# A change to a kernel

A Trainium2 kernel in raw Bass. Each change is traced through the code before it is run; then its result is given, and at the end why.

## The inputs

From the reference program:

~~~python
kernel_name = 'mk_metaformer_d4_conv_nchw256_r4_406051'
~~~

The reference program's inputs, by name, type and shape:

~~~text
x: float32 [8, 64, 16, 16]
L0_conv_Wq: float32 [64, 64]
L0_conv_bq: float32 [64]
L0_conv_Wk: float32 [64, 64]
L0_conv_bk: float32 [64]
L0_conv_Wv: float32 [128, 64]
L0_conv_bv: float32 [128]
L0_conv_Wf: float32 [64, 64]
L0_conv_bf: float32 [64]
L0_conv_bn_gamma: float32 [64]
L0_conv_bn_beta: float32 [64]
L0_conv_bn_mean: float32 [64]
L0_conv_bn_var: float32 [64]
L0_ffn_router_w: float32 [8, 64]
L0_ffn_w1: float32 [8, 64, 64]
L0_ffn_b1: float32 [8, 64]
L0_ffn_w2: float32 [8, 64, 64]
L0_ffn_b2: float32 [8, 64]
L1_conv_qkv_w: float32 [192, 64]
L1_conv_qkv_b: float32 [192]
L1_conv_fc_w: float32 [4, 4]
L1_conv_fc_b: float32 [4]
L1_conv_ln_g: float32 [16]
L1_conv_ln_b: float32 [16]
L1_conv_proj_w: float32 [64, 64]
L1_conv_proj_b: float32 [64]
L1_ffn_gate_w: float32 [64, 16]
L1_ffn_gate_b: float32 [16]
L1_ffn_w1: float32 [16, 64, 128]
L1_ffn_w2: float32 [16, 64, 128]
L1_ffn_w3: float32 [16, 128, 64]
L2_conv_phi_w: float32 [24, 256]
L2_conv_phi_b: float32 [24]
L2_conv_rms_w: float32 [256]
L2_conv_alpha_pre: float32 [1]
L2_conv_alpha_post: float32 [1]
L2_conv_alpha_res: float32 [1]
L2_conv_conv_w: float32 [64, 64, 3, 3]
L2_conv_conv_b: float32 [64]
L2_ffn_router_w: float32 [8, 64]
L2_ffn_w1: float32 [8, 64, 64]
L2_ffn_b1: float32 [8, 64]
L2_ffn_w2: float32 [8, 64, 64]
L2_ffn_b2: float32 [8, 64]
L3_conv_codebook: float32 [256, 64]
L3_ffn_gate_w: float32 [64, 8]
L3_ffn_gate_b: float32 [8]
L3_ffn_W1: float32 [8, 64, 128]
L3_ffn_b1: float32 [8, 128]
L3_ffn_W2: float32 [8, 128, 64]
L3_ffn_b2: float32 [8, 64]
~~~

## The kernel

This version passes the check below. Parts that the changes do not touch are left out, as marked.

~~~python
import concourse.bass as bass
from concourse import mybir
from contextlib import ExitStack
B, C, H, W = 8, 64, 16, 16
P = 128
NT = B * H * W // P
HALF = NT // 2
NPIX = H * W
DILS = (1, 2, 4, 8)
PADX = 8
CODES = 256
EPS_C, EPS_T = 1e-6, 1e-5
MOE = [dict(E=8, D2=64, act="gelu", skip=True, norm=True, swiglu=False),
       dict(E=16, D2=128, act="silu", skip=False, norm=True, swiglu=True),
       dict(E=8, D2=64, act="gelu", skip=True, norm=True, swiglu=False),
       dict(E=8, D2=128, act="gelu", skip=False, norm=False, swiglu=False)]
PACKS = {
    "c0": [("wqkv", P, 256), ("xT", P, NT * C), ("bqkv", P, 256), ("ident", P, P), ("headmask", P, 128),
           ("headmean", P, P), ("blockmask", P, 16)],
    "c1": [("xR", P, NT * C), ("wf", P, 64), ("bf", P, 64), ("bng", P, 64), ("bnb", P, 64),
           ("bnm", P, 64), ("bnv", P, 64)],
    "r": [("rw0", P, 8), ("rw1", P, 16), ("rw2", P, 8), ("rw3", P, 8), ("gb1", P, 16), ("gb3", P, 8),
# ... lines 23 to 33 left out
STAGED = ("m0", "m1", "m2", "m3")
WSCALE = 64.0
CSCALE = 16.0
SPLIT = [("c0", "wqkv"), ("r", "rw0"), ("m0", "w1_0"), ("m0", "w2_0"), ("l1", "qkvw"), ("r", "rw1"), ("m1", "w1_1"),
         ("m1", "wu_1"), ("m1", "w2_1"), ("l2", "convw"), ("r", "rw2"), ("m2", "w1_2"), ("m2", "w2_2"), ("l2", "cbT"),
         ("r", "rw3"), ("m3", "w1_3"), ("m3", "w2_3")]
HALF_PACK = [("identh", P, P), ("rowshift", P, 3 * P), ("sel0", 16, 4 * P), ("sel1", 32, 16 * P), ("sel3", 16, 8 * P)]
def pack_columns(spec):
    at, where = 0, {}
    for name, rows, cols in spec:
        where[name] = (at, rows, cols)
        at += cols
    return where, at
def metaformer(nc: bass.Bass, dram, codebook, out):
    fp32, fp16, i32, u32 = mybir.dt.float32, mybir.dt.float16, mybir.dt.int32, mybir.dt.uint32
    ALU = mybir.AluOpType
    ACT = mybir.ActivationFunctionType
    AX = mybir.AxisListType.X
    ctx = ExitStack()
    with ctx:
        def sb(name, shape, dt=fp32):
            return ctx.enter_context(nc.sbuf_tensor(name, shape, dt))
        def sem(name):
            return ctx.enter_context(nc.semaphore(name))
# ... lines 58 to 60 left out
        for pk, spec in PACKS.items():
            where, width = pack_columns(spec)
            if pk in STAGED:
                packs[pk] = kvx_mem[:, staged_at:staged_at + width]
                staged_at += width
            else:
                packs[pk] = sb("pack_" + pk, [P, width])[:, :]
            for name, (at, rows, cols) in where.items():
# ... lines 69 to 73 left out
        WH, WL = {}, {}
        for _, name in SPLIT + [("", "mix"), ("", "projs")]:
            cols = K[name].shape[1] if name in K else 64
            WH[name] = sb(name + "_high", [P, cols], fp16)[:, :]
            WL[name] = sb(name + "_low", [P, cols], fp16)[:, :]
        res = sb("res", [P, NT, C])
        base = sb("base", [P, NT, C])
        xn = sb("xn", [P, NT, C])
        xt = sb("xt", [P, NT, 2, C], fp16)
        xs = sb("xs", [P, NT * P], fp16)
        bst = sb("bst", [P, NT, 6])
        mv = sb("mv", [P, NT, 2])
        veps = sb("veps", [P, 64])
        rstd = sb("rstd", [P, 64])
        seed = sb("seed", [P, 64], i32)
        newt = sb("newt", [P, NT])
        qkv = kvx_mem[:, 0:NT * 256].rearrange("p (t c) -> p t c", c=256)
        big = sb("big", [P, 2 * 2304])
        qC = sb("qC", [P, HALF, P])
        ms = sb("ms", [P, 32])
        kvm = sb("kvm", [P, 4, P])
        kvc = sb("kvc", [P, 4, 16])
        kvs = sb("kvs", [P, 64])
        gsum = sb("gsum", [P, 4])
        lg_mem = sb("lg_mem", [P, NT * 72])
        bdc = lg_mem[:, 0:512].rearrange("p (j b c) -> p j b c", j=4, b=16)
        bdg = lg_mem[:, 512:1024].rearrange("p (j b c) -> p j b c", j=4, b=16)
        eg = big[:, 2048:3072].rearrange("p (j n) -> p j n", j=4)
        qkg = big[:, 3072:4096].rearrange("p (j n) -> p j n", j=4)
        bns = sb("bns", [P, 64])
        wfs = sb("wfs", [P, 64])
# ... lines 105 to 148 left out
        DEPTH = 8
        HIGH_LAG, LOW_LAG, LAG = 2, 3, 5
        ring = DEPTH * 512
        g = kvx_mem[:, 0:ring].rearrange("p (a c) -> p a c", a=DEPTH)
        gw = kvx_mem[:, ring:2 * ring].rearrange("p (a c) -> p a c", a=DEPTH)
        gh = kvx_mem[:, 2 * ring:5 * ring // 2].bitcast(fp16).rearrange("p (a c) -> p a c", a=DEPTH)
        gl = kvx_mem[:, 5 * ring // 2:3 * ring].bitcast(fp16).rearrange("p (a c) -> p a c", a=DEPTH)
        u = big[:, 0:ring].rearrange("p (a c) -> p a c", a=DEPTH)
        bank = [ctx.enter_context(nc.psum_tensor(f"bank{i}", [P, 512], fp32)) for i in range(8)]
        loaded = {pk: sem("loaded_" + pk) for pk in packs}
        S = {n: sem(n) for n in (
            "vec_step src_ready high_ready low_ready halves_T chan_act chan_vec wsplit_high wsplit "
            "consts_set qkv_out qkv_in sq_ready qk_normed q_T q_chan kv_out kv_sq "
            "kvn_out heads_ready gate_out gmax_ready gexp_ready gated wf_in wf_out "
            "logits_out sub_ready exp_ready comb_ready comb_T comb_act comb_vec b2_ready "
            "h_out act_out branch_in cb_out weighted unit_high unit_low_vec unit_low_pool second_out acc_in "
            "pool_step guess_ready rstd_ready kv1_out kv1_in shift_out shift_in att_sub att_exp stk_ready mix_set mix_out pb_out pbias_in "
            "cent_ready fsq_ready proj_out "
            "pads_set stack_T stack_act xsum_ready pool_out phis_ready poolT_in co_out cz_ready "
            "ce_ready conv_out cb_sq zz_ready zc_ready dot_out dot_in idx_ready gathered vqdone stored").split()}
        block = ctx.enter_context(nc.Block())
        chunks = 4
        SPL = ["ln0", "ln1", "ln2", "stk", "fln", "ln3", "ln4", "ln5", "ln6", "ln7"]
        TRN = [x for x in SPL if x != "ln4"]
        units = [m["E"] * m["D2"] // P for m in MOE]
        first_unit = [chunks * sum(units[:m]) for m in range(4)]
        def tiles(h, i, k):
            return slice(2 * i + h, 2 * (i + k) + h - 1, 2)
        def low_on_pool(m, k):
            return MOE[m]["swiglu"] or k % 2 == 1
        def lows(m, k, pool):
            before = sum(low_on_pool(a, b) == pool for a in range(m) for b in range(chunks * units[a]))
            return before + sum(low_on_pool(m, b) == pool for b in range(k + 1))
        AFTER_MOE = ("ln2", "ln4", "ln6")
        def chunk_before(m, k, steps):
            c, left = divmod(k - LAG - steps, units[m])
            return c - 1 if left == 0 and 1 <= c < chunks and m < 3 else None
        @block.sync
        def _(sp):
            for pk in ("c0", "r", "m1", "l2", "m3"):
                sp.dma_start(packs[pk], dram[pk]).then_inc(loaded[pk], 16)
            for c in range(chunks):
                sp.wait_ge(S["acc_in"], 3 * chunks + c + 1)
                t = slice(4 * c, 4 * c + 4)
                sp.dma_start(out[:, t, :], res[:, t, :]).then_inc(S["stored"], 16)
            sp.wait_ge(S["stored"], 16 * chunks)
        @block.gpsimd
        def _(pool):
            nc.gpsimd.memset(ones[:, :], 1.0).then_inc(S["consts_set"], 1)
            nc.gpsimd.memset(zrow[:, :], 0.0).then_inc(S["consts_set"], 1)
            for n, (pk, name) in enumerate(SPLIT):
                pool.wait_ge(loaded[pk], 16)
                nc.gpsimd.tensor_scalar(K[name], K[name], WSCALE, 1.0, ALU.mult, ALU.mult)\
                    .then_inc(S["wsplit_high"], 1)
                pool.wait_ge(S["wsplit_high"], 2 * n + 1)
                nc.gpsimd.tensor_copy(WH[name], K[name]).then_inc(S["wsplit_high"], 1)
                pool.wait_ge(S["wsplit_high"], 2 * n + 2)
                nc.gpsimd.tensor_tensor(WL[name], K[name], WH[name], ALU.subtract).then_inc(S["wsplit"], 1)
            steps = [0]
            def pseq(ins):
                steps[0] += 1
                ins.then_inc(S["pool_step"], 1)
                pool.wait_ge(S["pool_step"], steps[0])
            def newton(m, c):
                t = slice(4 * c, 4 * c + 4)
                y, x, w = rstd[:, t], veps[:, t], newt[:, t]
                pool.wait_ge(S["guess_ready"], 3 * m + c + 1)
                for i in range(3):
                    pseq(nc.gpsimd.tensor_tensor(w, y, y, ALU.mult))
                    pseq(nc.gpsimd.tensor_tensor(w, w, x, ALU.mult))
                    pseq(nc.gpsimd.tensor_scalar(w, w, -0.5, 1.5, ALU.mult, ALU.add))
                    last = nc.gpsimd.tensor_tensor(y, y, w, ALU.mult)
                    if i < 2:
                        pseq(last)
                last.then_inc(S["rstd_ready"], 1)
            def unit_lows(m):
                for k in range(chunks * units[m] + LAG + 1):
                    c = chunk_before(m, k, 1)
                    if c is not None:
                        newton(m, c)
                    if k < chunks * units[m] and low_on_pool(m, k):
                        n = first_unit[m] + k
                        pool.wait_ge(S["unit_high"], n + 1)
                        nc.gpsimd.tensor_tensor(gl[:, n % DEPTH, :], gw[:, n % DEPTH, :], gh[:, n % DEPTH, :],
                                                ALU.subtract).then_inc(S["unit_low_pool"], 1)
            unit_lows(0)
            pool.wait_ge(S["second_out"], chunks * units[0])
            for x in (0, PADX + NT):
                nc.gpsimd.memset(kvx[:, :, x:x + PADX, :, :].rearrange("p r x a c -> p r (x a c)"), 0.0)\
                    .then_inc(S["pads_set"], 1)
            unit_lows(1)
            unit_lows(2)
            for x in range(NT):
                pool.wait_ge(S["idx_ready"], x + 1)
                nc.gpsimd.indirect_dma_start(
                    out=zq[:, x, :], out_offset=None, in_=codebook,
                    in_offset=bass.IndirectOffsetOnAxis(ap=ix8[:, x, 0:1], axis=0)).then_inc(S["gathered"], 16)
            unit_lows(3)
        @block.scalar
        def _(act):
            for pk in ("c1", "half", "m0", "l1", "m2"):
                act.dma_start(packs[pk], dram[pk]).then_inc(loaded[pk], 16)
            def high(name, c, src=xn):
                act.wait_ge(S["src_ready"], chunks * SPL.index(name) + c + 1)
                nc.scalar.activation(xt[:, 4 * c:4 * c + 4, 0, :], src[:, 4 * c:4 * c + 4, :], ACT.Copy)\
                    .then_inc(S["high_ready"], 1)
            def split(name):
                src = {"stk": stk, "fln": fx}.get(name, xn)
                for c in range(3 if name in AFTER_MOE else 0, chunks):
                    high(name, c, src)
                if name in TRN:
                    act.wait_ge(S["halves_T"], 2 * TRN.index(name) + 1)
                    nc.scalar.activation(xs[:, 0:1024], bank[6][:, :].bitcast(fp16), ACT.Copy)\
                        .then_inc(S["chan_act"], 1)
            def moe(m):
                cfg = MOE[m]
                E = cfg["E"]
                act.wait_ge(S["sub_ready"], m + 1)
                nc.scalar.activation(rp[:, :, 0:E], rl[:, :, 0:E], ACT.Exp).then_inc(S["exp_ready"], 1)
                act.wait_ge(S["comb_T"], 2 * m + 1)
                nc.scalar.activation(cT[0:2 * E, 0:1024], bank[4][0:2 * E, :].bitcast(fp16), ACT.Copy)\
                    .then_inc(S["comb_act"], 1)
                N = chunks * units[m]
                for k in range(N + LAG + 1):
                    n = first_unit[m] + k
                    c = chunk_before(m, k, 4)
                    if c is not None:
                        high(f"ln{2 * m + 2}", c)
                    if k < N:
                        act.wait_ge(S["h_out"], n + 1)
                        if n >= DEPTH:
                            act.wait_ge(S["second_out"], n - DEPTH + 1)
                        if cfg["swiglu"]:
                            nc.scalar.activation(g[:, n % DEPTH, :], bank[k % 2][:, :], ACT.Silu, scale=1 / WSCALE)\
                                .then_inc(S["act_out"], 1)
                        else:
                            nc.scalar.activation(g[:, n % DEPTH, :], bank[k % 4][:, :], ACT.Gelu,
                                                 bias=K[f"b1_{m}"][:, k % units[m]:k % units[m] + 1],
                                                 scale=1 / WSCALE).then_inc(S["act_out"], 1)
                    if HIGH_LAG <= k < N + HIGH_LAG:
                        n -= HIGH_LAG
                        act.wait_ge(S["weighted"], n + 1)
                        nc.scalar.activation(gh[:, n % DEPTH, :], gw[:, n % DEPTH, :], ACT.Copy)\
# ... lines 292 to 310 left out
            for n in range(8):
                i, r = n // 2, 2 * (n % 2)
                act.wait_ge(S["shift_out"], n + 1)
                for kv in range(2):
                    nc.scalar.activation(kvx[:, r, PADX:PADX + NT, kv, 16 * i:16 * i + 16],
                                         bank[n][:, :].rearrange("p (x a c) -> p x a c", a=2, c=16)[:, :, kv, :],
                                         ACT.Copy).then_inc(S["shift_in"], 1)
            act.wait_ge(S["att_sub"], 1)
            nc.scalar.activation(le[:, :, :, :, :], lg[:, :, :, :, :], ACT.Exp, scale=8 ** -0.5)\
                .then_inc(S["att_exp"], 1)
            split("stk")
            act.wait_ge(S["cent_ready"], 1)
# ... lines 323 to 347 left out
        def _(dve):
            V = nc.vector
            steps = [0]
            def seq(ins):
                steps[0] += 1
                ins.then_inc(S["vec_step"], 1)
                dve.wait_ge(S["vec_step"], steps[0])
            def bc(ap, n):
                return ap.unsqueeze(len(ap.shape)).broadcast_to(list(ap.shape) + [n])
            def row(ap, n):
                return ap.unsqueeze(1).broadcast_to([ap.shape[0], n] + list(ap.shape[1:]))
            def guess(dst, src, n):
                bits = seed[:, 0:n]
                seq(V.tensor_scalar(bits, src.bitcast(i32), 1, None, ALU.arith_shift_right))
                return V.tensor_scalar(dst.bitcast(i32), bits, -1.0, float(0x5F3759DF), ALU.mult, ALU.add)
            def rsqrt(dst, src, n):
                seq(guess(dst, src, n))
                bits = seed[:, 0:n]
                tmp = bits.bitcast(fp32)
                for _ in range(3):
                    seq(V.scalar_tensor_tensor(tmp, dst, -0.5, dst, ALU.mult, ALU.mult))
                    seq(V.tensor_tensor(tmp, tmp, src, ALU.mult))
                    seq(V.scalar_tensor_tensor(dst, tmp, 1.5, dst, ALU.add, ALU.mult))
            def low(name, c, src=xn):
                t = slice(4 * c, 4 * c + 4)
                dve.wait_ge(S["high_ready"], chunks * SPL.index(name) + c + 1)
                V.tensor_tensor(xt[:, t, 1, :], src[:, t, :], xt[:, t, 0, :], ALU.subtract)\
                    .then_inc(S["low_ready"], 1)
            def split(name):
                src = {"stk": stk, "fln": fx}.get(name, xn)
                for c in range(3 if name in AFTER_MOE else 0, chunks):
                    low(name, c, src)
                if name in TRN:
                    dve.wait_ge(S["halves_T"], 2 * TRN.index(name) + 2)
                    V.tensor_copy(xs[:, 1024:2048], bank[7][:, :].bitcast(fp16)).then_inc(S["chan_vec"], 1)
            def stats(src, x0, x1, eps):
                for x in range(x0, x1):
                    last = V.bn_stats(bst[:, x, :], src[:, x, :])
                seq(last)
                for x in range(x0, x1):
                    last = V.bn_aggr(mv[:, x, :], bst[:, x, :])
                seq(last)
                seq(V.tensor_scalar_add(veps[:, x0:x1], mv[:, x0:x1, 1], eps))
            def normed(src, x0, x1):
                seq(V.tensor_tensor(xn[:, x0:x1, :], src[:, x0:x1, :], bc(mv[:, x0:x1, 0], C), ALU.subtract))
                for x in range(x0, x1, 4):
                    V.tensor_tensor(xn[:, x:x + 4, :], xn[:, x:x + 4, :], bc(rstd[:, x:x + 4], C), ALU.mult)\
                        .then_inc(S["src_ready"], 1)
            def ln(s, src, eps):
                x0 = 12 if f"ln{s}" in AFTER_MOE else 0
                stats(src, x0, NT, eps)
                rsqrt(rstd[:, x0:NT], veps[:, x0:NT], NT - x0)
                normed(src, x0, NT)
                dve.wait_ge(S["src_ready"], chunks * SPL.index(f"ln{s}") + chunks)
                split(f"ln{s}")
            def routing(m):
                cfg = MOE[m]
                E = cfg["E"]
                L, Pb, Kk, O1, O2 = (a[:, :, 0:E] for a in (rl, rp, rk, o1, o2))
                mxl, sm, m1, m2, r1, den = (a[:, :] for a in rm)
                rank = row(K["rank8" if E == 8 else "rank16"], NT)
                dve.wait_ge(S["logits_out"], m + 1)
                src = bank[5][:, 0:NT * E].rearrange("p (t e) -> p t e", e=E)
                if f"gb{m}" in K:
                    seq(V.scalar_tensor_tensor(L, src, 1 / WSCALE, row(K[f"gb{m}"], NT), ALU.mult, ALU.add))
                else:
                    seq(V.tensor_scalar_mul(L, src, 1 / WSCALE))
                seq(V.tensor_reduce(mxl, L, AX, ALU.max))
                V.tensor_tensor(L, L, bc(mxl, E), ALU.subtract).then_inc(S["sub_ready"], 1)
                if cfg["skip"]:
                    V.tensor_tensor(base[:, :, :], res[:, :, :], xn[:, :, :], ALU.add)
                dve.wait_ge(S["exp_ready"], m + 1)
                seq(V.tensor_reduce(sm, Pb, AX, ALU.add))
# ... lines 421 to 450 left out
            def moe(m):
                cfg = MOE[m]
                routing(m)
                U = units[m]
                N = chunks * U
                for k in range(N + LAG + 1):
                    n = first_unit[m] + k
                    if k < N:
                        dve.wait_ge(S["act_out"], n + 1)
                        src = g[:, n % DEPTH, :]
                        if cfg["swiglu"]:
                            V.tensor_tensor(u[:, n % DEPTH, :], src, bank[2 + k % 2][:, :], ALU.mult)\
                                .then_inc(S["branch_in"], 1)
                            dve.wait_ge(S["branch_in"], k + 1)
                            src = u[:, n % DEPTH, :]
                        dve.wait_ge(S["cb_out"], n + 1)
                        V.tensor_tensor(gw[:, n % DEPTH, :], src, bank[4 + k % 2][:, :], ALU.mult)\
                            .then_inc(S["weighted"], 1)
                    if LOW_LAG <= k < N + LOW_LAG and not low_on_pool(m, k - LOW_LAG):
                        n -= LOW_LAG
                        dve.wait_ge(S["unit_high"], n + 1)
                        V.tensor_tensor(gl[:, n % DEPTH, :], gw[:, n % DEPTH, :], gh[:, n % DEPTH, :],
                                        ALU.subtract).then_inc(S["unit_low_vec"], 1)
                    c = chunk_before(m, k, 3)
                    if c is not None:
                        dve.wait_ge(S["rstd_ready"], 3 * m + c + 1)
                        normed(res, 4 * c, 4 * c + 4)
                    c = chunk_before(m, k, 4)
                    if c is not None:
                        low(f"ln{2 * m + 2}", c)
                    if k > LAG and (k - LAG) % U == 0:
                        c = (k - LAG) // U - 1
                        dve.wait_ge(S["second_out"], first_unit[m] + U * (c + 1))
                        src = base if cfg["skip"] else res
                        t = slice(4 * c, 4 * c + 4)
                        acc = bank[6 + c % 2][:, 0:256].rearrange("p (t c) -> p t c", c=C)
                        V.scalar_tensor_tensor(res[:, t, :], acc, 1 / (WSCALE * CSCALE), src[:, t, :],
                                               ALU.mult, ALU.add).then_inc(S["acc_in"], 1)
                        if c < 3 and m < 3:
                            dve.wait_ge(S["acc_in"], m * chunks + c + 1)
                            stats(res, 4 * c, 4 * c + 4, EPS_C)
                            guess(rstd[:, t], veps[:, t], 4).then_inc(S["guess_ready"], 1)
                dve.wait_ge(S["acc_in"], (m + 1) * chunks)
            dve.wait_ge(loaded["c0"], 16)
            ln(0, K["xT"].rearrange("p (t c) -> p t c", c=C), EPS_C)
            dve.wait_ge(loaded["c1"], 16)
            seq(V.tensor_scalar_add(small[:, :], K["bnv"], 1e-5))
            rsqrt(bns[:, :], small[:, :], 64)
            seq(V.tensor_tensor(bns[:, :], bns[:, :], K["bng"], ALU.mult))
            V.tensor_tensor(wfs[:, :], K["wf"], bns[:, :], ALU.mult)
            seq(V.tensor_tensor(bfs[:, :], K["bf"], K["bnm"], ALU.subtract))
            seq(V.tensor_tensor(bfs[:, :], bfs[:, :], bns[:, :], ALU.mult))
            V.tensor_tensor(bfs[:, :], bfs[:, :], K["bnb"], ALU.add).then_inc(S["wf_in"], 1)
            for n in range(8):
                dve.wait_ge(S["qkv_out"], n + 1)
                V.scalar_tensor_tensor(qkv[:, 2 * n:2 * n + 2, :],
                                       bank[n % 4][:, :].rearrange("p (t c) -> p t c", c=256), 1 / WSCALE,
                                       row(K["bqkv"], 2), ALU.mult, ALU.add).then_inc(S["qkv_in"], 1)
            dve.wait_ge(S["sq_ready"], 1)
            seq(V.tensor_reduce(veps[:, 0:32], big[:, 0:2048].rearrange("p (t c) -> p t c", c=64), AX, ALU.add))
            seq(V.tensor_scalar(veps[:, 0:32], veps[:, 0:32], 1.0 / 64, 1e-8, ALU.mult, ALU.add))
            rsqrt(ms[:, :], veps[:, 0:32], 32)
            qk = qkv[:, :, 0:P].rearrange("p t (a c) -> p t a c", a=2)
            rq = ms[:, :].rearrange("p (t a) -> p t a", a=2)
# ... lines 515 to 523 left out
            dve.wait_ge(S["kvn_out"], 1)
            seq(V.tensor_scalar_add(veps[:, :], bank[5][:, 0:64], 1e-8))
            rsqrt(kvs[:, :], veps[:, :], 64)
            seq(V.tensor_tensor(flat, flat, kvs[:, :], ALU.mult))
            seq(V.tensor_reduce(gsum[:, :], kvc[:, :, 8:16], AX, ALU.add))
# ... lines 529 to 533 left out
            for j in range(2):
                last = V.tensor_reduce(small[:, 2 * j:2 * j + 2],
                                       bank[2 + j][:, :].rearrange("p (a c) -> p a c", c=NPIX), AX, ALU.max)
            seq(last)
            V.tensor_scalar_mul(small[:, 4:8], small[:, 0:4], -1.0 / 128).then_inc(S["gmax_ready"], 1)
            dve.wait_ge(S["gexp_ready"], 4)
# ... lines 540 to 546 left out
            for h in range(2):
                q = slice(64 * h, 64 * h + 64)
                for j in range(2):
                    last = V.scalar_tensor_tensor(res[q, 8 * j:8 * j + 8, :],
                                                  bank[2 * h + j][q, :].rearrange("p (t c) -> p t c", c=C), 0.0,
                                                  xR[q, 8 * j:8 * j + 8, :], ALU.max, ALU.add)
            seq(last)
            dve.wait_ge(loaded["r"], 16)
            ln(1, res, EPS_T)
            moe(0)
            ln(2, res, EPS_C)
            dve.wait_ge(loaded["l1"], 16)
            seq(V.tensor_tensor(mix[:, :].rearrange("p (t c) -> p t c", c=16),
                                K["fcmask"].rearrange("p (t c) -> p t c", c=16), bc(K["fcrep"], 16), ALU.mult))
            for h in range(2):
                q = slice(64 * h, 64 * h + 64)
                V.tensor_tensor(mix[q, :], mix[q, :], K["ident"][q, 64 * h:64 * h + 64], ALU.add)
            seq(V.tensor_scalar_mul(projs[:, :], K["projw"], K["lng"]))
            for name, a in (("mix", mix[:, :]), ("projs", projs[:, :])):
                seq(V.tensor_scalar_mul(WH[name], a, WSCALE))
                V.scalar_tensor_tensor(WL[name], a, WSCALE, WH[name], ALU.mult, ALU.subtract)\
                    .then_inc(S["mix_set"], 1)
            for n in range(8):
                t = slice(2 * n, 2 * n + 2)
                dve.wait_ge(S["kv1_out"], n + 1)
                src = bank[n % 4][:, 0:384].rearrange("p (t c) -> p t c", c=192)
                V.scalar_tensor_tensor(q1[:, t, :], src[:, :, 0:64], 1 / WSCALE, row(K["qkvb"][:, 0:64], 2),
                                       ALU.mult, ALU.add)
                V.scalar_tensor_tensor(kvx[:, 1, PADX + 2 * n:PADX + 2 * n + 2, :, :].rearrange("p t a c -> p t (a c)"),
                                       src[:, :, 64:192], 1 / WSCALE, row(K["qkvb"][:, 64:192], 2), ALU.mult, ALU.add)\
                    .then_inc(S["kv1_in"], 1)
            dve.wait_ge(S["kv1_in"], 8)
            dve.wait_ge(S["pb_out"], 1)
            V.tensor_tensor(pbias[:, :], bank[4][:, 0:64], K["projb"], ALU.add).then_inc(S["pbias_in"], 1)
            dve.wait_ge(S["pads_set"], 2)
            for r in (1, 0, 2):
                for i, d in enumerate(DILS):
                    if r != 1:
                        dve.wait_ge(S["shift_in"], 2 * (2 * i + r // 2) + 2)
                    pr = big[:, 2304 * (i % 2):2304 * (i % 2) + 768].rearrange("p (x s c) -> p x s c", s=3, c=16)
                    for s in range(3):
                        x0 = PADX + (s - 1) * d
                        last = V.tensor_tensor(pr[:, :, s, :], q1[:, :, 16 * i:16 * i + 16],
                                               kvx[:, r, x0:x0 + NT, 0, 16 * i:16 * i + 16], ALU.mult)
                    seq(last)
                    for hd in range(2):
                        V.tensor_reduce(lg[:, :, i, hd, 3 * r:3 * r + 3], pr[:, :, :, 8 * hd:8 * hd + 8], AX, ALU.add)
# ... lines 594 to 596 left out
            seq(V.tensor_reduce(lm[:, :], lg3, AX, ALU.max))
            V.tensor_tensor(lg3, lg3, bc(lm[:, :], 9), ALU.subtract).then_inc(S["att_sub"], 1)
            dve.wait_ge(S["att_exp"], 1)
            seq(V.tensor_reduce(ls[:, :], le3, AX, ALU.add))
            seq(V.reciprocal(ls[:, :], ls[:, :]))
            for i, d in enumerate(DILS):
                pv = big[:, 2304 * (i % 2):2304 * (i % 2) + 2304].rearrange("p (x c t) -> p x c t", c=16, t=9)
                for t in range(9):
                    r, s = t // 3, t % 3
                    x0 = PADX + (s - 1) * d
                    last = V.tensor_tensor(
                        pv[:, :, :, t].rearrange("p x (h c) -> p x h c", h=2), bc(le[:, :, i, :, t], 8),
                        kvx[:, r, x0:x0 + NT, 1, 16 * i:16 * i + 16].rearrange("p x (h c) -> p x h c", h=2),
                        ALU.mult)
                seq(last)
                seq(V.tensor_reduce(stk[:, :, 16 * i:16 * i + 16], pv, AX, ALU.add))
            s3 = stk[:, :, :].rearrange("p x (g c) -> p (x g) c", c=8)
            for c in range(chunks):
                q = slice(32 * c, 32 * c + 32)
                V.tensor_tensor(s3[:, q, :], s3[:, q, :], bc(ls[:, q], 8), ALU.mult).then_inc(S["src_ready"], 1)
            dve.wait_ge(S["src_ready"], chunks * SPL.index("stk") + chunks)
            split("stk")
            V.tensor_tensor(base[:, :, :], res[:, :, :], row(pbias[:, :], NT), ALU.add).then_inc(S["stk_ready"], 1)
            dve.wait_ge(S["mix_out"], 1)
            for h in range(2):
                last = V.scalar_tensor_tensor(fx[:, 8 * h:8 * h + 8, :],
                                              bank[h][:, :].rearrange("p (x c) -> p x c", c=C), 1 / WSCALE,
                                              row(K["fcb"], 8), ALU.mult, ALU.add)
            seq(last)
            f3 = fx[:, :, :].rearrange("p x (t c) -> p (x t) c", c=16)
            seq(V.tensor_reduce(small[:, :], f3, AX, ALU.add))
            seq(V.tensor_scalar_mul(small[:, :], small[:, :], 1.0 / 16))
            V.tensor_tensor(f3, f3, bc(small[:, :], 16), ALU.subtract).then_inc(S["cent_ready"], 1)
            dve.wait_ge(S["fsq_ready"], 1)
            seq(V.tensor_reduce(veps[:, :], fq[:, :, :].rearrange("p x (t c) -> p (x t) c", c=16), AX, ALU.add))
            seq(V.tensor_scalar(veps[:, :], veps[:, :], 1.0 / 16, 1e-5, ALU.mult, ALU.add))
            rsqrt(rstd[:, :], veps[:, :], 64)
            for c in range(chunks):
                q = slice(16 * c, 16 * c + 16)
                V.tensor_tensor(f3[:, q, :], f3[:, q, :], bc(rstd[:, q], 16), ALU.mult).then_inc(S["src_ready"], 1)
            dve.wait_ge(S["src_ready"], chunks * SPL.index("fln") + chunks)
            split("fln")
            dve.wait_ge(S["proj_out"], 1)
            for h in range(2):
                t = slice(8 * h, 8 * h + 8)
                last = V.scalar_tensor_tensor(res[:, t, :], bank[h][:, :].rearrange("p (x c) -> p x c", c=C),
                                              1 / WSCALE, base[:, t, :], ALU.mult, ALU.add)
            seq(last)
            ln(3, res, EPS_T)
            moe(1)
            ln(4, res, EPS_C)
            V.tensor_reduce(xsum[:, :], xn[:, :, :].rearrange("p x c -> p c x"), AX, ALU.add).then_inc(S["xsum_ready"], 1)
            dve.wait_ge(loaded["l2"], 16)
# ... lines 650 to 665 left out
            M = hx[:, 8:24].rearrange("p (a b) -> p a b", b=4)
            MT = hx[:, 8:24].rearrange("p (a b) -> p b a", b=4)
# ... lines 668 to 676 left out
            seq(V.tensor_scalar_mul(cbs[:, :], K["convb"], sc[:, 3:4]))
            seq(V.scalar_tensor_tensor(base[:, :, :], xn[:, :, :], sc[:, 4:5], res[:, :, :], ALU.mult, ALU.add))
            seq(V.tensor_tensor(base[:, :, :], base[:, :, :], row(cbs[:, :], NT), ALU.add))
            for h in range(2):
                dve.wait_ge(S["conv_out"], h + 1)
                last = V.scalar_tensor_tensor(res[:, 8 * h:8 * h + 8, :],
                                              bank[h][:, :].rearrange("p (x c) -> p x c", c=C), sc[:, 5:6],
                                              base[:, 8 * h:8 * h + 8, :], ALU.mult, ALU.add)
            seq(last)
            ln(5, res, EPS_T)
            moe(2)
            ln(6, res, EPS_C)
            dve.wait_ge(S["wsplit"], len(SPLIT))
            V.tensor_tensor(cb2, K["cbT"], K["cbT"], ALU.mult).then_inc(S["cb_sq"], 1)
# ... lines 691 to 706 left out
            seq(V.tensor_tensor(zq[:, :, :], zq[:, :, :], xn[:, :, :], ALU.add))
            seq(V.tensor_tensor(res[:, :, :], res[:, :, :], zq[:, :, :], ALU.add))
            dve.wait_ge(S["vec_step"], steps[0])
            ln(7, res, EPS_T)
            moe(3)
        @block.tensor
        def _(pe):
            T = nc.tensor
            ident = K["ident"]
            def transposed(name):
                for j in range(2):
                    if name in AFTER_MOE:
                        pe.wait_ge(S["acc_in"], chunks * AFTER_MOE.index(name) + 3 + j)
                    for x in range(8):
                        if x % 4 == 0:
                            pe.wait_ge(S["low_ready"], chunks * SPL.index(name) + 2 * j + x // 4 + 1)
                        mm = T.transpose(bank[6 + j][:, :].bitcast(fp16)[:, P * x:P * x + P],
                                         xt[:, 8 * j + x, :, :].rearrange("p a c -> p (a c)"), K["identh"])
                    mm.then_inc(S["halves_T"], 1)
            def chan_ready(name):
                pe.wait_ge(S["chan_act"], TRN.index(name) + 1)
                pe.wait_ge(S["chan_vec"], TRN.index(name) + 1)
            def project(dst, x, name):
                T.matmul(dst, xs[:, P * x:P * x + P], WH[name], start=True, stop=False)
                return T.matmul(dst, xs[:, P * x:P * x + P], WL[name], start=False, stop=True)
            def split_weights(name):
                pe.wait_ge(S["wsplit"], [b for _, b in SPLIT].index(name) + 1)
            def moe(m):
                cfg = MOE[m]
                E, U = cfg["E"], units[m]
                sel = K["sel1" if m == 1 else "sel3" if m == 3 else "sel0"]
                N = chunks * U
                n0 = first_unit[m]
                ahead = 0 if cfg["swiglu"] else 1
                def first(k):
                    n, c, un = n0 + k, k // U, k % U
# ... lines 743 to 753 left out
                def spread(k):
                    n, c, un = n0 + k, k // U, k % U
                    if k >= 2:
                        pe.wait_ge(S["weighted"], n - 1)
                    T.matmul(bank[4 + k % 2][:, :], sel[:, P * un:P * un + P], cT[0:2 * E, 512 * c:512 * c + 512],
                             start=True, stop=True).then_inc(S["cb_out"], 1)
                def second(k):
                    n, c, un = n0 + k, k // U, k % U
                    out_bank = bank[6 + c % 2]
                    if un == 0:
                        if m * chunks + c >= 2:
                            pe.wait_ge(S["acc_in"], m * chunks + c - 1)
                        if not cfg["swiglu"]:
                            for t in range(4):
# ... lines 768 to 772 left out
                    for part, a in ((gh, 0), (gl, 1)):
                        if a == 1:
                            on_pool = low_on_pool(m, k)
                            pe.wait_ge(S["unit_low_pool" if on_pool else "unit_low_vec"], lows(m, k, on_pool))
                        for t in range(4):
                            for b, w in ((0, WH), (1, WL)):
# ... lines 779 to 858 left out
            transposed("ln2")
            pe.wait_ge(S["mix_set"], 2)
            T.matmul(bank[4][:, 0:64], K["lnb"][0:64, :], K["projw"][0:64, :], start=True, stop=True)\
                .then_inc(S["pb_out"], 1)
            chan_ready("ln2")
            split_weights("qkvw")
            for n in range(8):
                if n >= 4:
                    pe.wait_ge(S["kv1_in"], n - 3)
                for e in range(2):
                    mm = project(bank[n % 4][:, 192 * e:192 * e + 192], 2 * n + e, "qkvw")
                mm.then_inc(S["kv1_out"], 1)
            pe.wait_ge(S["kv1_in"], 8)
            pe.wait_ge(S["pbias_in"], 1)
            for n in range(8):
                i = n // 2
                mm = T.matmul(bank[n][:, :], K["shift"][:, P * n:P * n + P],
                              kvx[:, 1, PADX:PADX + NT, :, 16 * i:16 * i + 16], start=True, stop=True)
                mm.then_inc(S["shift_out"], 1)
            for name, weight, done in (("stk", "mix", "mix_out"), ("fln", "projs", "proj_out")):
                transposed(name)
# ... lines 880 to 884 left out
            moe(1)
            pe.wait_ge(S["low_ready"], chunks * SPL.index("ln4") + chunks)
            for x in range(NT):
                if x >= 4:
# ... lines 889 to 932 left out
def kernel(**inputs):
# ... lines 934 to 976 left out
    parts["lng"] = np.tile(v["L1_conv_ln_g"], 8)[:, None]
    parts["lnb"] = np.broadcast_to(np.tile(v["L1_conv_ln_b"], 8)[:, None], (P, P))
# ... lines 979 to 993 left out
    for name, E, per, size in (("sel0", 8, 2, 1.0), ("sel1", 16, 1, 1 / WSCALE), ("sel3", 8, 1, 1.0)):
        expert = np.arange(E // per * P) // (P // per)
        parts[name] = (np.tile(np.arange(E), 2)[:, None] == expert[None, :]) * size
    def pack(spec, dtype):
        where, width = pack_columns(spec)
        a = np.zeros((P, width), dtype)
        for name, (at, rows, cols) in where.items():
            a[0:rows, at:at + cols] = parts[name].astype(dtype) if dtype != np.float32 else parts[name]
        return a
# ... lines 1003 to 1008 left out
    for name, a in arrays.items():
        dram[name[3:]] = nc.dram_tensor(name, a.shape, mybir.dt.from_np(a.dtype), kind="ExternalInput").ap()
    codebook = dram.pop("codebook")
    out = nc.dram_tensor("out_tokens", (P, NT, C), mybir.dt.float32, kind="ExternalOutput").ap()
# ... lines 1013 to 1017 left out
~~~

## The check

Each version is built for the chip and then run in the instruction-level simulator with its race detector on. The run must end, and the outputs must be finite and agree with the reference within bounds. A version can fail by a data race, a semaphore race, a deadlock, NaN or inf, wrong values, a read of memory that it has not written, or a refusal by the build. The simulator fills memory that was never written with NaN and refuses most reads of bytes that still belong to an earlier tile.

## Change 1, to the kernel above

~~~diff
--- before.py
+++ after.py
@@ -86,7 +86,7 @@
         veps = sb("veps", [P, 64])
         rstd = sb("rstd", [P, 64])
         seed = sb("seed", [P, 64], i32)
-        newt = sb("newt", [P, NT])
+        newt = sb("newt", [P, 8])
         qkv = kvx_mem[:, 0:NT * 256].rearrange("p (t c) -> p t c", c=256)
         big = sb("big", [P, 2 * 2304])
         qC = sb("qC", [P, HALF, P])
@@ -162,7 +162,7 @@
             "kvn_out heads_ready gate_out gmax_ready gexp_ready gated wf_in wf_out "
             "logits_out sub_ready exp_ready comb_ready comb_T comb_act comb_vec b2_ready "
             "h_out act_out branch_in cb_out weighted unit_high unit_low_vec unit_low_pool second_out acc_in "
-            "pool_step guess_ready rstd_ready kv1_out kv1_in shift_out shift_in att_sub att_exp stk_ready mix_set mix_out pb_out pbias_in "
+            "pool_step guess_ready kv1_out kv1_in shift_out shift_in att_sub att_exp stk_ready mix_set mix_out pb_out pbias_in "
             "cent_ready fsq_ready proj_out "
             "pads_set stack_T stack_act xsum_ready pool_out phis_ready poolT_in co_out cz_ready "
             "ce_ready conv_out cb_sq zz_ready zc_ready dot_out dot_in idx_ready gathered vqdone stored").split()}
@@ -180,9 +180,8 @@
             before = sum(low_on_pool(a, b) == pool for a in range(m) for b in range(chunks * units[a]))
             return before + sum(low_on_pool(m, b) == pool for b in range(k + 1))
         AFTER_MOE = ("ln2", "ln4", "ln6")
-        def chunk_before(m, k, steps):
-            c, left = divmod(k - LAG - steps, units[m])
-            return c - 1 if left == 0 and 1 <= c < chunks and m < 3 else None
+        def early(m, k, steps):
+            return m < 3 and k == LAG + 2 * units[m] + steps
         @block.sync
         def _(sp):
             for pk in ("c0", "r", "m1", "l2", "m3"):
@@ -209,23 +208,19 @@
                 steps[0] += 1
                 ins.then_inc(S["pool_step"], 1)
                 pool.wait_ge(S["pool_step"], steps[0])
-            def newton(m, c):
-                t = slice(4 * c, 4 * c + 4)
-                y, x, w = rstd[:, t], veps[:, t], newt[:, t]
-                pool.wait_ge(S["guess_ready"], 3 * m + c + 1)
-                for i in range(3):
-                    pseq(nc.gpsimd.tensor_tensor(w, y, y, ALU.mult))
-                    pseq(nc.gpsimd.tensor_tensor(w, w, x, ALU.mult))
-                    pseq(nc.gpsimd.tensor_scalar(w, w, -0.5, 1.5, ALU.mult, ALU.add))
-                    last = nc.gpsimd.tensor_tensor(y, y, w, ALU.mult)
-                    if i < 2:
-                        pseq(last)
-                last.then_inc(S["rstd_ready"], 1)
+            def newton(m):
+                y, x, w = rstd[:, 0:8], veps[:, 0:8], newt[:, :]
+                pool.wait_ge(S["guess_ready"], m + 1)
+                pool.wait_ge(S["pool_step"], steps[0])
+                pseq(nc.gpsimd.tensor_tensor(w, y, y, ALU.mult))
+                pseq(nc.gpsimd.tensor_tensor(w, w, x, ALU.mult))
+                pseq(nc.gpsimd.tensor_scalar(w, w, -0.5, 1.5, ALU.mult, ALU.add))
+                steps[0] += 1
+                nc.gpsimd.tensor_tensor(y, y, w, ALU.mult).then_inc(S["pool_step"], 1)
             def unit_lows(m):
                 for k in range(chunks * units[m] + LAG + 1):
-                    c = chunk_before(m, k, 1)
-                    if c is not None:
-                        newton(m, c)
+                    if any(early(m, k, i) for i in (2, 3, 4)):
+                        newton(m)
                     if k < chunks * units[m] and low_on_pool(m, k):
                         n = first_unit[m] + k
                         pool.wait_ge(S["unit_high"], n + 1)
@@ -254,7 +249,7 @@
                     .then_inc(S["high_ready"], 1)
             def split(name):
                 src = {"stk": stk, "fln": fx}.get(name, xn)
-                for c in range(3 if name in AFTER_MOE else 0, chunks):
+                for c in range(2 if name in AFTER_MOE else 0, chunks):
                     high(name, c, src)
                 if name in TRN:
                     act.wait_ge(S["halves_T"], 2 * TRN.index(name) + 1)
@@ -271,9 +266,9 @@
                 N = chunks * units[m]
                 for k in range(N + LAG + 1):
                     n = first_unit[m] + k
-                    c = chunk_before(m, k, 4)
-                    if c is not None:
-                        high(f"ln{2 * m + 2}", c)
+                    if early(m, k, 6):
+                        high(f"ln{2 * m + 2}", 0)
+                        high(f"ln{2 * m + 2}", 1)
                     if k < N:
                         act.wait_ge(S["h_out"], n + 1)
                         if n >= DEPTH:
@@ -375,7 +370,7 @@
                     .then_inc(S["low_ready"], 1)
             def split(name):
                 src = {"stk": stk, "fln": fx}.get(name, xn)
-                for c in range(3 if name in AFTER_MOE else 0, chunks):
+                for c in range(2 if name in AFTER_MOE else 0, chunks):
                     low(name, c, src)
                 if name in TRN:
                     dve.wait_ge(S["halves_T"], 2 * TRN.index(name) + 2)
@@ -394,7 +389,7 @@
                     V.tensor_tensor(xn[:, x:x + 4, :], xn[:, x:x + 4, :], bc(rstd[:, x:x + 4], C), ALU.mult)\
                         .then_inc(S["src_ready"], 1)
             def ln(s, src, eps):
-                x0 = 12 if f"ln{s}" in AFTER_MOE else 0
+                x0 = 8 if f"ln{s}" in AFTER_MOE else 0
                 stats(src, x0, NT, eps)
                 rsqrt(rstd[:, x0:NT], veps[:, x0:NT], NT - x0)
                 normed(src, x0, NT)
@@ -471,13 +466,16 @@
                         dve.wait_ge(S["unit_high"], n + 1)
                         V.tensor_tensor(gl[:, n % DEPTH, :], gw[:, n % DEPTH, :], gh[:, n % DEPTH, :],
                                         ALU.subtract).then_inc(S["unit_low_vec"], 1)
-                    c = chunk_before(m, k, 3)
-                    if c is not None:
-                        dve.wait_ge(S["rstd_ready"], 3 * m + c + 1)
-                        normed(res, 4 * c, 4 * c + 4)
-                    c = chunk_before(m, k, 4)
-                    if c is not None:
-                        low(f"ln{2 * m + 2}", c)
+                    if early(m, k, 5):
+                        dve.wait_ge(S["pool_step"], 12 * (m + 1))
+                        normed(res, 0, 8)
+                    if early(m, k, 7):
+                        low(f"ln{2 * m + 2}", 0)
+                        low(f"ln{2 * m + 2}", 1)
+                    if early(m, k, 1):
+                        dve.wait_ge(S["acc_in"], m * chunks + 2)
+                        stats(res, 0, 8, EPS_C)
+                        guess(rstd[:, 0:8], veps[:, 0:8], 8).then_inc(S["guess_ready"], 1)
                     if k > LAG and (k - LAG) % U == 0:
                         c = (k - LAG) // U - 1
                         dve.wait_ge(S["second_out"], first_unit[m] + U * (c + 1))
@@ -486,10 +484,6 @@
                         acc = bank[6 + c % 2][:, 0:256].rearrange("p (t c) -> p t c", c=C)
                         V.scalar_tensor_tensor(res[:, t, :], acc, 1 / (WSCALE * CSCALE), src[:, t, :],
                                                ALU.mult, ALU.add).then_inc(S["acc_in"], 1)
-                        if c < 3 and m < 3:
-                            dve.wait_ge(S["acc_in"], m * chunks + c + 1)
-                            stats(res, 4 * c, 4 * c + 4, EPS_C)
-                            guess(rstd[:, t], veps[:, t], 4).then_inc(S["guess_ready"], 1)
                 dve.wait_ge(S["acc_in"], (m + 1) * chunks)
             dve.wait_ge(loaded["c0"], 16)
             ln(0, K["xT"].rearrange("p (t c) -> p t c", c=C), EPS_C)
~~~

### Trace

1. The hunks in order.
 - `newt` becomes `[P, 8]`.
 - The semaphore `rstd_ready` leaves the list.
 - `chunk_before` is replaced by `early(m, k, steps)`, true at `k == LAG + 2*units[m] + steps` with m < 3.
 - Pool `newton(m)` does one iteration on `rstd[:, 0:8]`, `veps[:, 0:8]`, `newt`, with increments on `pool_step`. `unit_lows` calls it at steps 2, 3 and 4.
 - Activation `split` starts at c = 2 for AFTER_MOE names, and `high` of chunks 0 and 1 moves to step 6.
 - Vector `split` starts at c = 2, and `ln` uses x0 = 8.
 - Vector `moe` gets normed(0, 8) at step 5, `low` 0 and 1 at step 7, and stats plus guess at step 1. The stats block after each `acc_in` goes.

2. Do all steps fall inside the loops? `units` is 4, 16, 4, 8. With U=4, early steps 1 to 7 are k = 14 to 20, and `range(N + LAG + 1)` ends at k = 21. With U=16 they are k = 38 to 44, loop end 69. Every step fires exactly once, and for m=3 none does. Pool's loop has the same bounds, so newton is called at k = 15, 16, 17 (39, 40, 41 for m=1).

3. Is `res[:, 0:8]` final when stats reads it? The update for chunk c sits at `(k - LAG) % U == 0`: for U=4, c=0 at k=9 and c=1 at k=13. Step 1 is k=14, and it waits `acc_in >= m*chunks + 2`, so both completions are in. In m=1, c=1 comes at k=37 and stats at 38. Later updates (c=2 at k=17 or 53) touch columns 8:12 only, disjoint from what normed reads.

4. Pool counts. Each newton adds 3 through `pseq` and 1 through the last instruction, so 4; three calls make 12 per layer. Totals are 12, 24, 36, which match `12 * (m + 1)` on Vector. No other printed Pool instruction increments `pool_step`. With m=0 the opening wait is for 0, which holds at once, and `guess_ready >= 1` precedes it. With m=1 it waits for 12 and `guess_ready >= 2`; the guess increments number one per layer, so m + 1 is right.

5. Is the iteration chain ordered across the three calls? The last `tensor_tensor(y, y, w)` is not waited on immediately, and a unit low may follow. The next call begins with `pool.wait_ge(S["pool_step"], steps[0])`, before it writes w or reads y. That matters, because the last `tensor_tensor(y, y, w)` reads w and writes y. Within a call each result but the last passes through `pseq`. The final multiply of the third call is awaited by Vector through 12*(m+1), and by the next layer's first newton. Only Pool increments, in a chain of waits, so no other increment can meet a wait.

6. Is the seed for Pool safe? `stats` ends in `seq` on `veps`, and `guess` sequences its shift and then writes rstd with the `guess_ready` increment. Pool reads both after that wait. Does anything rewrite `veps[:, 0:8]`, `rstd[:, 0:8]` or `mv[:, 0:8]` between steps 1 and 5? The per-chunk stats block is gone, and the printed Vector body between holds only unit work and the c=2 residual for m=0 or m=2. Part of routing is left out, but it runs before the loop. Overwriting old rstd at step 1 is also safe: the preceding `ln` waited on all its `src_ready`.

7. Can the moved waits form a cycle with U=4? Vector k=18 waits for Pool's third newton. Pool reaches it after its low for unit 15, which wants `unit_high` 16, issued by Activation at k=17 after `weighted` 16 from Vector k=15. Activation's step 6 is k=19, so it blocks on `src_ready` only after that high is out. Pool k=15 wants guess from Vector k=14; Pool's prior low, unit 13, needs Vector k=13. Vector k=14 needs Activation k=14 and nothing later from Pool. Vector's low at k=20 wants `high_ready` from Activation k=19, which wants `src_ready` from Vector k=18. All point backwards.

8. With U=16 every low is on Pool. Vector k=42 waits on the newton at Pool k=41, behind low 40, which needs `unit_high` for unit 40: Activation k=42, needing `weighted` from Vector k=40 and the activation of unit 42. That one wants `second_out` for unit 34, whose lows precede newton on Pool, and `h_out` of 42. The body of `first` is left out; the visible `bank[k % 2]` and `bank[2 + k % 2]` leave its bank reuse to units two back. Activation's high at k=43 follows Vector 42, and Vector's low at k=44 follows Activation 43. No loop shows. Pool at k=39 waits for guess at Vector k=38, whose activation needs `second_out` for unit 30, also served already.

9. Counts on the chained semaphores. `normed(res, 0, 8)` gives two `src_ready` increments (x = 0, 4), and `ln` with x0=8 gives two more, x = 8, 12; total 4 per name, as `chunks * SPL.index(name) + c + 1` expects. `high` and `low` give 0, 1 early and 2, 3 in split: 4 each. `transposed` still waits `low_ready` up to 2*j + x//4 + 1, and its `acc_in` waits for banks 6 and 7 are unchanged.

10. Does `normed` overwrite `xn` or `high` overwrite `xt` too soon? The `base` addition reading xn is in routing, before the loop. The `xt` readers, the transposes of ln{2m+1}, were finished once Activation and Vector had passed the `halves_T` waits. Inside normed the subtraction is sequenced before the multiplies; low reads xn only after `high_ready`, which itself follows `src_ready`.

11. Removed names: `rstd_ready` and `chunk_before` have no remaining use in the printed lines; the omitted ones cannot be judged. Shapes: y, x, w are all [P, 8] fp32 in SBUF, legal for Pool; `rsqrt` for ln takes n = 8 and seed columns 0:8, on Vector, sequenced. Columns 8:16 of mv and rstd get values from ln's own stats and rsqrt before normed reads them. Three iterations keep the former accuracy.

12. Weighing. The riskiest new access is Vector's read of `rstd[:, 0:8]` in normed after Pool's split iterations; `dve.wait_ge(S["pool_step"], 12 * (m + 1))` closes it, with Pool's own opening wait ordering the iterations. No fault was found in the printed lines; the forecast is a pass.

Verdict before the run: it passes the check (chance of passing: 92 in 100).

### Result

The version passed the check.

## Why change 1 passed

A near version failed with a data race:

~~~text
RaceCondition: Single-core race (core 0)
READ(res) without proper synchronization with prior op WRITE(res) which is DVE instruction #230, but this READ is only synchronized with DVE instructions through #227.
Prior Instruction I-1772 : DVE TensorScalarPtr wait:S[second_out]>=8 out=[dt.float32@res_set+256:[[1024, 128], [1, 256]]] in=[dt.float32@bank7_set:[[512, 128], [1, 256]], 0.0009765625, dt.float32@base_set+256:[[1024, 128], [1, 256]]] op0=AluOpType.mult reverse0=False op1=AluOpType.add reverse1=False apply_transpose=False is_tensor_scalar_addr=False is_scalar_tensor_tensor=True is_tensor_tensor_scan=False negate_second_output=False  update:S[acc_in]++1
[cut]
~~~

From that version to this one:

~~~diff
--- before.py
+++ after.py
@@ -474,4 +474,5 @@
                         low(f"ln{2 * m + 2}", 1)
                     if early(m, k, 1):
+                        dve.wait_ge(S["acc_in"], m * chunks + 2)
                         stats(res, 0, 8, EPS_C)
                         guess(rstd[:, 0:8], veps[:, 0:8], 8).then_inc(S["guess_ready"], 1)
~~~

The risky place is the moved statistics. Before, `stats(res, 4 * c, 4 * c + 4, EPS_C)` directly followed `dve.wait_ge(S["acc_in"], m * chunks + c + 1)`. The change removes both, and one `stats(res, 0, 8, EPS_C)` now runs at `early(m, k, 1)`, which is k = 14 for m = 0. The chunk 1 residual is issued at k = 13 on the same Vector queue. `dve.wait_ge(S["acc_in"], m * chunks + 2)` holds `stats` until both updates, chunks 0 and 1, are complete.

The near version lacks only that line. Its message names the write as DVE #230: `S[second_out]>=8`, `bank7`, `res_set+256`, 256 elements, `S[acc_in]++1`. That is m = 0, c = 1, writing `res[:, 4:8, :]`. The reader is not printed; likely it is a `bn_stats` in `stats`, since it is synchronized only through #227.

The deciding rule is in the message and on the VectorE page: queue order on the Vector engine does not by itself make a read after a write safe; the checker wants a wait or an explicit drain between them. That page also measured that one intervening DVE op removes the staleness. Here the k = 14 weighting multiply stands between (that trip's low, of unit 11, is on Pool), so harm from the near version on a chip is unclear and not run.

The trace in hindsight. The forecast was right. Step 3 decided it: it placed the chunk 1 update at k = 13, `stats` at k = 14, and quoted the `acc_in` wait that the near version lacks. It did not state that same-engine order is insufficient, and step 12 ranked the `rstd` read as riskiest instead; the code closes that one with `12 * (m + 1)`. Recounted: trips 14 to 20 and 38 to 44, loop ends 21 and 69, four `pool_step` increments per call and 12 per layer, four `src_ready` per name. Step 8 rested on the left-out body of `first`, and step 11 on unseen uses of removed names; the pass settles both for the simulator, as it does the left-out part of routing in step 6.

To carry over. When per-chunk work on one Vector queue is merged and moved to a later loop trip, check that a wait that covers the last producing instruction, or an explicit drain, stands before it, because queue order across the intervening trips does not order the read for the checker.
